# A change to a kernel

A Trainium2 kernel in Tile. Each change is traced through the code before it is run; then its result is given, and at the end why.

## The inputs

From the reference program:

~~~python
kernel_name = 'mk_gnn_preln_d2_gnn_r8_076e07'
~~~

The reference program's inputs, by name, type and shape:

~~~text
x: float32 [6250, 256]
src: int32 [100000]
dst: int32 [100000]
edge_type_6: int32 [100000]
node_type_3: int32 [6250]
L0_gnn_Wk: float32 [3, 256, 256]
L0_gnn_bk: float32 [3, 256]
L0_gnn_Wq: float32 [3, 256, 256]
L0_gnn_bq: float32 [3, 256]
L0_gnn_Wv: float32 [3, 256, 256]
L0_gnn_bv: float32 [3, 256]
L0_gnn_Wa: float32 [3, 256, 256]
L0_gnn_ba: float32 [3, 256]
L0_gnn_rel_pri: float32 [6, 4]
L0_gnn_rel_att: float32 [6, 4, 64, 64]
L0_gnn_rel_msg: float32 [6, 4, 64, 64]
L0_gnn_skip: float32 [3]
L0_gnn_ln_g: float32 [3, 256]
L0_gnn_ln_b: float32 [3, 256]
L1_gnn_W: float32 [256, 256]
L1_gnn_att_src: float32 [4, 64]
L1_gnn_att_dst: float32 [4, 64]
L1_gnn_bias: float32 [256]
L1_gnn_gamma: float32 [256]
L1_gnn_beta: float32 [256]
~~~

## The kernel

This version passes the check below. Parts that the changes do not touch are left out, as marked.

~~~python
# ... lines 1 to 4 stand in the diff
from concourse._compat import with_exitstack
from concourse.masks import make_identity
F32 = mybir.dt.float32
I32 = mybir.dt.int32
BF16 = mybir.dt.bfloat16
AF = mybir.ActivationFunctionType
OP = mybir.AluOpType
AX = mybir.AxisListType
PSUM = bass.MemoryType.PSUM
DRAM = bass.MemoryType.DRAM
P = 128
BIG = 3.0e38
FINITE = 2.9e38
# ... lines 18 to 48 left out
):
    nc = tc.nc
    N, D = x.shape
    E = src.shape[0]
    T = Wk.shape[0]
    R, H = rel_pri.shape
    DK = D // H
    FC = D // P
    BN = P - 2
    NB = -(-N // BN)
    LAST = N - (NB - 1) * BN
    NJ = 7
    WHOLE = E // (P * P)
    REST = E - WHOLE * P * P
    G = 32
    NT = WHOLE * P + P // 2
    EL = NT * P
    TC = NT // 8
    SC = P // H
    SL = EL // SC
    assert D == 256 and H == 4 and DK == 64 and R < 7 and N < 8191 - BN
    assert WHOLE + 1 == NJ and NB <= 50 and REST <= 14 * P and NT % G == 0 and TC <= P and SL * SC == EL
    pers = ctx.enter_context(tc.tile_pool(name="pers", bufs=1))
    dram = ctx.enter_context(tc.tile_pool(name="dram", bufs=1, space=DRAM))
    key_d = dram.tile([1, EL + 2], F32, name="key_d")
    dst_d = dram.tile([1, EL + 2], F32, name="dst_d")
    row_d = dram.tile([1, EL], BF16, name="row_d")
    prev_d = dram.tile([1, EL], F32, name="prev_d")
# ... lines 77 to 86 stand in the diff
    xw_d = dram.tile([N, H * XW], F32, name="xw_d")
    AV = D + 2
    def dap(t, offset, ap):
        a = t[:, :]
        return bass.AP(tensor=a.tensor, offset=a.offset + offset, ap=ap)
    def bcast(a, n, parts=P):
        return bass.AP(tensor=a.tensor, offset=a.offset, ap=[[0, parts], [1, n]])
    ident = pers.tile([P, P], F32, name="ident")
    make_identity(nc, ident)
    ones = pers.tile([P, P], F32, name="ones")
    nc.vector.memset(ones, 1.0)
    ipart_i = pers.tile([P, 1], I32, name="ipart_i")
    nc.gpsimd.iota(ipart_i, pattern=[[0, 1]], base=0, channel_multiplier=1)
    ipart = pers.tile([P, 1], F32, name="ipart")
    nc.vector.tensor_copy(ipart, ipart_i)
    ifree_i = pers.tile([P, P], I32, name="ifree_i")
    nc.gpsimd.iota(ifree_i, pattern=[[1, P]], base=0, channel_multiplier=0)
    ifree = pers.tile([P, P], F32, name="ifree")
# ... lines 105 to 112 stand in the diff
    nhas = pers.tile([P, NB], F32, name="nhas")
    rnrel = pers.tile([P, NB], F32, name="rnrel")
    alpha = pers.tile([P, NB], F32, name="alpha")
    nalpha = pers.tile([P, NB], F32, name="nalpha")
    def norm_stats(pool, a, tag):
        st = pool.tile([P, nc.vector.BN_STATS_DIM], F32, name="st_" + tag)
        nc.vector.bn_stats(out=st, in_=a)
        mv = pool.tile([P, nc.vector.BN_AGGR_DIM], F32, name="mv_" + tag)
        nc.vector.bn_aggr(out=mv, in_=st)
        rs = pool.tile([P, 1], F32, name="rs_" + tag)
        nc.scalar.activation(rs, mv[:, 1:2], AF.Sqrt, bias=eps_t)
        nc.vector.reciprocal(rs, rs)
# ... lines 125 to 133 left out
    def load_types(pool, b):
# ... lines 135 to 140 left out
        oh = pool.tile([T, P], F32, name="ntype_oh")
        nc.vector.tensor_scalar(oh, t[:T], ipart[:T], None, op0=OP.is_equal)
        return t, oh
    def by_type(pool, psum, a, nt, tag):
        ps = psum.tile([P, FC, P], F32, name="nps")
        for c in range(FC):
            nc.tensor.transpose(ps[:, c, :], a[:, c * P : (c + 1) * P], ident)
        m = pool.tile([P, T, FC, P], F32, name=tag)
        for t in range(T):
            nc.vector.scalar_tensor_tensor(
                m[:, t], nt[:, None, :].to_broadcast([P, FC, P]), float(t), ps, op0=OP.is_equal, op1=OP.mult
            )
        return m
    def linear_rows(ps, m, W, oh, bias):
        for t in range(T):
# ... lines 156 to 166 stand in the diff
        nwork = st.enter_context(tc.tile_pool(name="nwork", bufs=2))
        ps_t = st.enter_context(tc.tile_pool(name="ps_t", bufs=1, space=PSUM))
        ps_n = st.enter_context(tc.tile_pool(name="ps_n", bufs=6, space=PSUM))
        W = NJ * P
        RR = 50
        full_rest = REST // P
        def load_edges(a, fill, name):
            t = sbig.tile([P, NJ, P], I32, name=name, tag=name)
# ... lines 175 to 190 left out
        NONE = 8191
        dst_s = load_edges(dst, NONE, "dst_s")
        typ_s = load_edges(edge_type, 7, "typ_s")
        src_s = load_edges(src, 0, "src_s")
# ... lines 195 to 203 left out
        wq_s, wk_s, wv_s = load_w(nconst, Wq, "wq_s"), load_w(nconst, Wk, "wk_s"), load_w(nconst, Wv, "wv_s")
        bk_s, bq_s, bv_s = load_b(nconst, bk, "bk_s"), load_b(nconst, bq, "bq_s"), load_b(nconst, bv, "bv_s")
        ra_s = nconst.tile([P, FC, R, DK], F32, name="ra_s")
        rm_s = nconst.tile([P, FC, R, DK], F32, name="rm_s")
# ... lines 208 to 231 left out
        nt_c = ps_n.tile([P, NB], F32, name="nps")
# ... lines 233 to 237 left out
        for t in range(T):
            one = swork.tile([P, NB], F32, name="one")
# ... lines 240 to 245 left out
        def node_inputs(b):
            xb = xbuf[:, b % XB, :]
            load_rows(xb, x, b)
            nt, oh = load_types(nwork, b)
            mean, rs = norm_stats(nwork, xb, "n")
            hb = nwork.tile([P, D], F32, name="hb")
            nc.vector.tensor_scalar(hb, xb, mean, rs, op0=OP.subtract, op1=OP.mult)
            nc.scalar.activation(hb, hb, AF.Relu)
            store_rows(h_d, b, hb)
            return by_type(nwork, ps_n, hb, nt, "hm"), oh
# ... lines 256 to 264 stand in the diff
                    for t in range(T):
                        for c in range(FC):
                            nc.tensor.matmul(
                                tp[:, o, :], W[:, t, c, cols], m[:, t, c, :], start=(t == 0 and c == 0), stop=False
                            )
# ... lines 270 to 285 stand in the diff
            nc.vector.tensor_copy(dst_f, dst_s)
            past = sbig.tile([P, NB + 1], F32, name="past")
            flat = dst_f.rearrange("q j p -> q (j p)")
            for b in range(NB):
                if b % 2:
                    junk = sort_s[:, 0, :]
                    nc.vector.tensor_scalar(
                        junk, flat, float(b * BN), 0.0, op0=OP.is_ge, op1=OP.add, accum_out=past[:, b : b + 1]
                    )
                else:
                    junk = sort_s[:, 1, :]
                    edge = swork.tile([P, 1], F32, name="edge", bufs=4)
# ... lines 298 to 301 left out
            num_ps = ps_n.tile([NB, 2], F32, name="nps")
# ... lines 303 to 306 left out
            last = sbig.tile([NB, 1], F32, name="last")
# ... lines 308 to 321 left out
            B = [sort_s[:, i, :].rearrange("q (j p) -> q j p", p=P) for i in range(2)]
            A = [sort_s[:, 2, :], sbig.tile([P, W], F32, name="cols1", tag="cols1")]
            word = B[0].bitcast(I32)
# ... lines 325 to 336 left out
            gray_t = sbig.tile([P, W], I32, name="gray_t", tag="gray_t")
# ... lines 338 to 366 left out
                ps = ps_t.tile([P, 8 * P], F32, name="turn")
# ... lines 368 to 415 left out
            def node_in_block(o, d, b, r):
                nc.vector.scalar_tensor_tensor(o, b, -float(BN), d, op0=OP.mult, op1=OP.add)
                far = sbig.tile(list(o.shape), F32, name="far", tag="far")
                nc.vector.tensor_scalar(far, r, 7.0, 1000.0, op0=OP.is_equal, op1=OP.mult)
                nc.vector.tensor_tensor(o, o, far, op=OP.add)
                nc.vector.tensor_scalar(o, o, 1.0, 1000.0, op0=OP.add, op1=OP.min)
                return far
# ... lines 423 to 436 left out
            def store(d, o, t):
                v = t.rearrange("q (j p) -> q j p", p=P)
                nc.sync.dma_start(dap(d, o, [[P, P], [P * P, NJ - 1], [1, P]]), v[:, : NJ - 1, :])
                nc.sync.dma_start(dap(d, o + (NJ - 1) * P * P, [[P, P // 2], [1, P]]), v[: P // 2, NJ - 1, :])
            def load(t, d, o):
                v = t.rearrange("q (j p) -> q j p", p=P)
                nc.sync.dma_start(v[:, : NJ - 1, :], dap(d, o, [[P, P], [P * P, NJ - 1], [1, P]]))
                nc.sync.dma_start(v[: P // 2, NJ - 1, :], dap(d, o + (NJ - 1) * P * P, [[P, P // 2], [1, P]]))
            key_i = sbig.tile([P, W], I32, name="key_i", tag="dst_s")
            nc.vector.tensor_scalar(key_i, wr, 13, None, op0=OP.logical_shift_right)
            key_f = sbig.tile([P, W], F32, name="key_f", tag="typ_s")
            nc.vector.tensor_copy(key_f, key_i)
# ... lines 449 to 455 stand in the diff
            dlr = sbig.tile([P, W], F32, name="dlr", tag="gray_t")
            far = node_in_block(dlr, dr, block_of(dr, "br"), rr)
            nc.vector.scalar_tensor_tensor(drf, far, 16.0, dr, op0=OP.mult, op1=OP.add)
            store(dst_d, 1, drf)
            dlh = sbig.tile([P, W], BF16, name="dlh")
# ... lines 461 to 472 stand in the diff
                nc.vector.tensor_reduce(whole, other.rearrange("q (j p) -> q j p", p=P), AX.X, OP.min)
                nc.sync.dma_start(dap(wd, 0, [[1, P], [P, NJ - 1]]), whole[:, : NJ - 1])
                nc.sync.dma_start(dap(wd, (NJ - 1) * P, [[1, P // 2], [1, 1]]), whole[: P // 2, NJ - 1 :])
            dc = field(wc, 16, NONE, [P, NT], "dc", "dst_s")
# ... lines 477 to 483 stand in the diff
                yield
                ps = turn(lambda j: begins[:, i, j * P : (j + 1) * P])
                nc.vector.tensor_copy(start[:, :, i], ps[:, :NT])
        sort = sort_edges()
        ahead = node_inputs(0)
        for b in range(NB):
            next(sort, None)
            mine, ahead = ahead, node_inputs(b + 1) if b + 1 < NB else None
# ... lines 492 to 688 stand in the diff
        pp = st.enter_context(tc.tile_pool(name="e0p", bufs=8, space=PSUM))
        wa_s, ba_s = load_w(cst, Wa, "wa_s"), load_b(cst, ba, "ba_s")
        gb_s = cst.tile([T, 2, D], F32, name="gb_s")
        nc.scalar.dma_start(gb_s[:, 0, :], ln_g)
        nc.scalar.dma_start(gb_s[:, 1, :], ln_b)
        gw_s = cst.tile([P, FC, D], F32, name="gw_s")
        nc.scalar.dma_start(gw_s, gW.rearrange("(c p) o -> p c o", p=P))
        asd = cst.tile([P, 2, D], F32, name="asd")
        nc.scalar.dma_start(asd[:, 0, :], bcast(att_src, D))
        nc.scalar.dma_start(asd[:, 1, :], bcast(att_dst, D))
        a_sd = cst.tile([P, NB, 2, H], F32, name="a_sd")
# ... lines 700 to 704 left out
        def block(b):
# ... lines 706 to 708 left out
            nt, oh = load_types(wk, b)
# ... lines 710 to 714 left out
            tr = pp.tile([P, D], F32, name="nps")
            linear_rows(tr, m, wa_s, oh, ba_s)
            gb = pp.tile([P, 2, D], F32, name="nps")
# ... lines 718 to 738 left out
            hp = pp.tile([P, FC, P], F32, name="nps")
# ... lines 740 to 743 left out
            wp = pp.tile([P, D], F32, name="nps")
# ... lines 745 to 748 left out
            pr = wk.tile([P, 2, H, DK], F32, name="pr")
# ... lines 750 to 757 left out
        for b in range(NB + 3):
            if b < NB:
                parts.append(block(b))
            for p in parts[::-1]:
                next(p, None)
            parts = parts[-3:]
        es = cst.tile([P, NB, 2 * H], F32, name="es")
        nc.vector.tensor_copy(es[:, :, :H], a_sd[:, :, 1, :])
        nc.vector.tensor_add(es[:, :, H:], a_sd[:, :, 0, :], a_sd[:, :, 1, :])
        nc.vector.scalar_tensor_tensor(es[:, :, H:], es[:, :, H:], 0.2, es[:, :, H:], op0=OP.mult, op1=OP.max)
        for i in range(3):
# ... lines 769 to 776 stand in the diff
    nc.vector.memset(acc1, 0.0)
    with ExitStack() as st:
        C, GT = G, 4
        NC, GC = NT // C, C // GT
        cst = st.enter_context(tc.tile_pool(name="b1k", bufs=1))
        cp = st.enter_context(tc.tile_pool(name="b1c", bufs=2))
        op = st.enter_context(tc.tile_pool(name="b1o", bufs=1))
        rp = st.enter_context(tc.tile_pool(name="b1r", bufs=2 * GC + 3))
        wp = st.enter_context(tc.tile_pool(name="b1w", bufs=2))
        pa = st.enter_context(tc.tile_pool(name="b1a", bufs=1, space=PSUM))
        pt = st.enter_context(tc.tile_pool(name="b1t", bufs=2, space=PSUM))
        pp = st.enter_context(tc.tile_pool(name="b1p", bufs=4, space=PSUM))
        sel = cst.tile([P, 2, P], F32, name="sel")
        for i, (p, sign) in enumerate(((0, -1.0), (P - 1, 1.0))):
            at = cst.tile([P, 1], F32, name="at%d" % i)
# ... lines 792 to 796 left out
        fp = pt.tile([P, 2, NC], F32, name="turn")
# ... lines 798 to 811 left out
            g = groups[i] = rp.tile([P, GT, H, XW], F32, name="rows")
            for j in range(GT):
                gather(g[:, j].rearrange("p h e -> p (h e)"), xw_d, idx[:, i * GT + j, 1:2])
        def chain(c, res):
            tiles = slice(c * C, (c + 1) * C)
            oh = node_by_edge(op, c, BF16)
            rows = cp.tile([P, 2, P], F32, name="rows")
# ... lines 819 to 859 left out
            top = cp.tile([P, H, C], F32, name="top")
            nc.vector.tensor_max(top, e, ad[:, H:, :])
            x = pt.tile([P, P], F32, name="turn")
# ... lines 863 to 871 left out
                ps = pt.tile([1, H, C], F32, name="turn")
# ... lines 873 to 877 left out
                got = cp.tile([1, H, C + 1], F32, name="got")
                flat = lambda v: rev(v.rearrange("p h t -> p (h t)"))
                nc.vector.tensor_tensor_scan(flat(got), flat(whole[:, way]), flat(run), -BIG, OP.add, OP.max)
                into = cp.tile([1, H, C], F32, name="into")
# ... lines 882 to 884 left out
                cps = pt.tile([P, 1], F32, name="turn")
                nc.tensor.transpose(cps, into.rearrange("p h t -> p (h t)"), ident[0:1, 0:1])
                col = cp.tile([P, 1], F32, name="col")
# ... lines 888 to 892 left out
            x = pt.tile([P, P], F32, name="turn")
# ... lines 894 to 897 left out
            ex = cp.tile([P, 2, H, C], F32, name="ex")
# ... lines 899 to 902 left out
                ps = pt.tile([P, H], F32, name="turn")
                nc.tensor.matmul(ps, sel[:, 1, :], res["m"][:, :, C - 1], start=True, stop=False)
                nc.tensor.matmul(ps, sel[:, 0, :], m[:, :, 0], start=False, stop=True)
                scale = cp.tile([P, H], F32, name="scale")
# ... lines 907 to 911 left out
            ends = cp.tile([P, C, H, 2], F32, name="ends")
# ... lines 913 to 918 left out
        res = {}
        for i in range(2 * GC + 3):
            gather_group(i)
        for _ in chain(0, res):
# ... lines 923 to 942 left out
                wv = wp.tile([P, GT, H, AW], F32, name="wrows")
# ... lines 944 to 950 left out
                oh = wp.tile([P, GT, P], F32, name="ebn")
# ... lines 952 to 959 left out
                    ps = pp.tile([P, H, AW], F32, name="aps")
# ... lines 961 to 973 left out
    with ExitStack() as st:
        cst = st.enter_context(tc.tile_pool(name="e1c", bufs=1))
        wk = st.enter_context(tc.tile_pool(name="e1w", bufs=3))
        pp = st.enter_context(tc.tile_pool(name="e1p", bufs=1, space=PSUM))
# ... lines 978 to 994 left out
        den = cst.tile([P, NB, H], F32, name="den")
# ... lines 996 to 1013 left out
        nc.scalar.activation(mu, sum_ps, AF.Copy, scale=1.0 / N)
# ... lines 1015 to 1024 left out
        nc.scalar.activation(sc, var_ps, AF.Sqrt, bias=eps_t, scale=1.0 / N)
# ... lines 1026 to 1052 left out
_OUTS = [((6250, 256), "float32")]
def kernel(**inputs):
# ... lines 1055 to 1061 left out
    for name in _INS:
        a = _np.ascontiguousarray(inputs[name])
        arrays[f"in_{name}_dram"] = a
        args.append(nc.dram_tensor(f"in_{name}_dram", a.shape, _mybir.dt.from_np(a.dtype), kind="ExternalInput").ap())
    for i, (shape, dtype) in enumerate(_OUTS):
        dt = _mybir.dt.from_np(_np.dtype(dtype))
        args.append(nc.dram_tensor(f"out_{i}_dram", shape, dt, kind="ExternalOutput").ap())
# ... lines 1069 to 1071 left out
    got = tuple(r.results[0][f"out_{i}_dram"] for i in range(len(_OUTS)))
    return got[0]
~~~

## The check

Each version is built for the chip and then run in the instruction-level simulator with its race detector on. The run must end, and the outputs must be finite and agree with the reference within bounds. A version can fail by a data race, a semaphore race, a deadlock, NaN or inf, wrong values, a read of memory that it has not written, or a refusal by the build. The simulator fills memory that was never written with NaN and refuses most reads of bytes that still belong to an earlier tile. Tile gives a tile its slot at its first write; tiles of one tag take their slots in the order in which the code first writes them, while other ready work may be reordered; a deadlock over slots is found when the kernel is built.

## Change 1, to the kernel above

~~~diff
--- before.py
+++ after.py
@@ -1,4 +1,4 @@
-from contextlib import ExitStack, nullcontext
+from contextlib import ExitStack
 import concourse.bass as bass
 import concourse.tile as tile
 from concourse import mybir
@@ -77,10 +77,11 @@
     next_d = dram.tile([1, EL], F32, name="next_d")
     wprev_d = dram.tile([1, NT], F32, name="wprev_d")
     wnext_d = dram.tile([1, NT], F32, name="wnext_d")
-    att_d = dram.tile([H, EL], F32, name="att_d")
-    wgt_d = dram.tile([H, EL], F32, name="wgt_d")
-    krel_d = dram.tile([N * R, D], F32, name="krel_d")
-    vrel_d = dram.tile([N * R, D], F32, name="vrel_d")
+    prev0_d = dram.tile([1, EL], F32, name="prev0_d")
+    next0_d = dram.tile([1, EL], F32, name="next0_d")
+    wprev0_d = dram.tile([1, NT], F32, name="wprev0_d")
+    wnext0_d = dram.tile([1, NT], F32, name="wnext0_d")
+    kv_d = dram.tile([N * R, 2 * D], F32, name="kv_d")
     h_d = dram.tile([N, D], F32, name="h_d")
     r_d = dram.tile([N, D], F32, name="r_d")
     XW = DK + 1
@@ -105,8 +106,9 @@
     nc.vector.tensor_copy(ifree, ifree_i)
     eps_t = pers.tile([P, 1], F32, name="eps_t")
     nc.vector.memset(eps_t, EPS)
-    dl = pers.tile([P, NT], F32, name="dl")
-    start = pers.tile([P, NT, 2], F32, name="start")
+    dl = pers.tile([P, NT], BF16, name="dl")
+    same = pers.tile([P, NT], F32, name="same")
+    start = pers.tile([P, NT, 2], BF16, name="start")
     blk = pers.tile([1, NT], I32, name="blk")
     idx = pers.tile([P, NT, 2], I32, name="idx")
     has = pers.tile([P, NB], F32, name="has")
@@ -156,11 +158,19 @@
             for c in range(FC):
                 nc.tensor.matmul(ps, m[:, t, c, :], W[:, t, c, :], start=(t == 0 and c == 0), stop=False)
         nc.tensor.matmul(ps, oh, bias, start=False, stop=True)
-    scorep = tc.tile_pool(name="scorep", bufs=1)
-    scores = scorep.__enter__()
-    qpool = tc.tile_pool(name="qpool", bufs=1)
-    q_all = qpool.__enter__().tile([P, NB, D], F32, name="q_all")
+    qapool = tc.tile_pool(name="qapool", bufs=1)
+    QA = qapool.__enter__().tile([P, NB + 1, AV], F32, name="QA")
+    nc.vector.memset(QA[:, 0, :D], 0.0)
+    nc.vector.memset(QA[:, :, D:], 0.0)
+    l0p = tc.tile_pool(name="l0p", bufs=1)
+    l0c = l0p.__enter__()
+    dl0 = l0c.tile([P, NT], BF16, name="dl0")
+    C = G
+    NC = NT // C
+    cont = l0c.tile([P, NC], F32, name="cont")
+    target = l0c.tile([P, NC], F32, name="target")
     with ExitStack() as st:
+        scores = st.enter_context(tc.tile_pool(name="scorep", bufs=1))
         sbig = st.enter_context(tc.tile_pool(name="sbig", bufs=1))
         swork = st.enter_context(tc.tile_pool(name="swork", bufs=2))
         nconst = st.enter_context(tc.tile_pool(name="nconst", bufs=1))
@@ -256,9 +266,10 @@
         def node_block(b, m, oh):
             qp = ps_n.tile([P, D], F32, name="nps")
             linear_rows(qp, m, wq_s, oh, bq_s)
-            nc.scalar.copy(q_all[:, b, :], qp)
+            nc.scalar.copy(QA[:, b + 1, :D], qp)
             n = rows_of(b)
-            for W, bias, A, table, name in ((wk_s, bk_s, ra_s, krel_d, "k"), (wv_s, bv_s, rm_s, vrel_d, "v")):
+            rel = nwork.tile([P, R, 2, H, DK], F32, name="rel")
+            for i, (W, bias, A, name) in enumerate(((wk_s, bk_s, ra_s, "k"), (wv_s, bv_s, rm_s, "v"))):
                 tp = ps_n.tile([P, FC, P], F32, name="nps")
                 for o in range(FC):
                     cols = slice(o * P, (o + 1) * P)
@@ -270,16 +281,15 @@
                     nc.tensor.matmul(tp[:, o, :], bias[:, cols], oh, start=False, stop=True)
                 ts = nwork.tile([P, FC, P], F32, name=name + "T")
                 nc.scalar.copy(ts, tp)
-                rel = nwork.tile([P, R, H, DK], F32, name=name + "rel")
                 for h in range(H):
                     rows = slice((h % 2) * DK, (h % 2 + 1) * DK)
                     rp = ps_n.tile([P, R, DK], F32, name="nps")
                     nc.tensor.matmul(rp, ts[rows, h // 2, :], A[rows, h // 2], start=True, stop=True)
-                    nc.scalar.copy(rel[:, :, h, :], rp)
-                nc.sync.dma_start(
-                    table[b * BN * R : (b * BN + n) * R, :].rearrange("(n r) d -> n (r d)", r=R),
-                    rel[1 : n + 1].rearrange("p r h e -> p (r h e)"),
-                )
+                    nc.scalar.copy(rel[:, :, i, h, :], rp)
+            nc.sync.dma_start(
+                kv_d[b * BN * R : (b * BN + n) * R, :].rearrange("(n r) d -> n (r d)", r=R),
+                rel[1 : n + 1].rearrange("p r i h e -> p (r i h e)"),
+            )
         def sort_edges():
             sort_s = scores.tile([P, 3, W], F32, name="sort_s", tag="scores")
             dst_f = sbig.tile([P, NJ, P], F32, name="dst_f", tag="dst_f")
@@ -449,7 +459,6 @@
             store(key_d, 1, key_f)
             other = sbig.tile([P, W], F32, name="other", tag="src_s")
             nc.vector.memset(other, 0.0)
-            load(other, key_d, 0)
             dr = field(wr, 16, NONE, [P, W], "dr", "dst_f")
             drf = sbig.tile([P, W], F32, name="drf", tag="cols1")
             rr = field(wr, 13, 7, [P, W], "rr", "tile_no")
@@ -461,12 +470,16 @@
             nc.vector.tensor_copy(dlh, dlr)
             store(row_d, 0, dlh)
             begins = sbig.tile([P, 2, W], F32, name="begins")
-            nc.vector.tensor_tensor(begins[:, 0, :], key_f, other, op=OP.not_equal)
-            for i, (d, wd) in enumerate(((prev_d, wprev_d), (next_d, wnext_d))):
-                load(other, dst_d, 2 * i)
-                nc.vector.tensor_tensor(other, drf, other, op=OP.is_equal)
-                if i == 0:
-                    nc.vector.tensor_scalar(begins[:, 1, :], other, -1.0, 1.0, op0=OP.mult, op1=OP.add)
+            for i, (ids, mine, o, d, wd) in enumerate((
+                (key_d, key_f, 0, prev0_d, wprev0_d),
+                (key_d, key_f, 2, next0_d, wnext0_d),
+                (dst_d, drf, 0, prev_d, wprev_d),
+                (dst_d, drf, 2, next_d, wnext_d),
+            )):
+                load(other, ids, o)
+                nc.vector.tensor_tensor(other, mine, other, op=OP.is_equal)
+                if o == 0:
+                    nc.vector.tensor_scalar(begins[:, i // 2, :], other, -1.0, 1.0, op0=OP.mult, op1=OP.add)
                 nc.vector.tensor_scalar(other, other, 1.0, BIG, op0=OP.subtract, op1=OP.mult)
                 store(d, 0, other)
                 whole = sbig.tile([P, NJ], F32, name="whole%d" % i)
@@ -477,7 +490,37 @@
             rc = field(wc, 13, 7, [P, NT], "rc", "tile_no")
             bc = block_of(dc, "bc")
             nc.vector.tensor_copy(blk, bc[0:1])
-            node_in_block(dl, dc, bc, rc)
+            nc.vector.memset(same[:, 0:1], 0.0)
+            nc.vector.tensor_tensor(same[:, 1:], bc[:, 1:], bc[:, : NT - 1], op=OP.is_equal)
+            keyc = sbig.tile([P, NT], F32, name="keyc", tag="src_s")
+            nc.vector.scalar_tensor_tensor(keyc, dc, 8.0, rc, op0=OP.mult, op1=OP.add)
+            dlf = sbig.tile([P, NT], F32, name="dlf", tag="gray_t")
+            node_in_block(dlf, dc, bc, rc)
+            nc.vector.tensor_copy(dl, dlf)
+            ends_in = sbig.tile([P, 3, NC], F32, name="ends_in")
+            nc.vector.tensor_copy(ends_in[:, 0, :], keyc[:, 0:NT:C])
+            nc.vector.tensor_copy(ends_in[:, 1, :], keyc[:, C - 1 : NT : C])
+            nc.vector.tensor_copy(ends_in[:, 2, :], dlf[:, C - 1 : NT : C])
+            ends_ps = ps_n.tile([P, 3, NC], F32, name="nps")
+            for i, p in enumerate((0, P - 1, P - 1)):
+                nc.tensor.matmul(
+                    ends_ps[:, i, :], ident[:, p : p + 1].to_broadcast([P, P]), ends_in[:, i, :], start=True, stop=True
+                )
+            ends = sbig.tile([P, 3, NC], F32, name="ends")
+            nc.vector.tensor_copy(ends, ends_ps)
+            nc.vector.memset(cont, 0.0)
+            nc.vector.tensor_tensor(cont[:, 1:], ends[:, 0, 1:], ends[:, 1, : NC - 1], op=OP.is_equal)
+            nc.vector.tensor_tensor(target, ends[:, 0, :], ends[:, 1, :], op=OP.is_equal)
+            nc.vector.tensor_tensor(target, target, cont, op=OP.mult)
+            nc.vector.memset(target[:, NC - 1 :], 0.0)
+            nc.vector.tensor_scalar(target, target, -1.0, 1.0, op0=OP.mult, op1=OP.add)
+            nc.vector.tensor_tensor(target[:, 1:], target[:, 1:], ends[:, 2, : NC - 1], op=OP.mult)
+            of_chunk = keyc[:, : NT - C].rearrange("p (c t) -> p c t", t=C)
+            nc.vector.tensor_tensor(
+                of_chunk, of_chunk, ends[:, 1, : NC - 1, None].to_broadcast([P, NC - 1, C]), op=OP.not_equal
+            )
+            nc.vector.memset(keyc[:, NT - C :], 1.0)
+            nc.vector.tensor_tensor(dl0, keyc, dlf, op=OP.mult)
             nc.vector.tensor_scalar(idx[:, :, 1], wc, NONE, None, op0=OP.bitwise_and)
             nc.vector.scalar_tensor_tensor(idx[:, :, 0], idx[:, :, 1], float(R), rc, op0=OP.mult, op1=OP.add)
             for i in range(2):
@@ -492,197 +535,328 @@
             node_block(b, *mine)
         for _ in sort:
             pass
-    att = scores.tile([P, NT, H], F32, name="att", tag="scores")
     def node_by_edge(pool, c, dtype=F32):
         a = pool.tile([P, G, P], BF16, name="nbe")
         nc.sync.dma_start(a.rearrange("p g e -> p (g e)"), dap(row_d, c * G * P, [[0, P], [1, G * P]]))
         o = a if dtype == BF16 else pool.tile([P, G, P], dtype, name="nbe_oh")
         nc.vector.tensor_scalar(o, a, ipart, None, op0=OP.is_equal)
         return o
-    def from_block(ps, oh, table, t, done):
-        after = tc.issue_after(done[-8]) if len(done) >= 8 else nullcontext()
-        with after:
-            b = nc.tensor.value_load(blk[0:1, t : t + 1], min_val=0, max_val=NB - 1)
-        rows = table[:, bass.ds(b, 1), :].rearrange("p a d -> p (a d)")
-        done.append(nc.tensor.matmul(ps, oh, rows, start=True, stop=True).ins)
     def gather(to, table, index):
         nc.gpsimd.indirect_dma_start(
             out=to, out_offset=None, in_=table[:, :], in_offset=bass.IndirectOffsetOnAxis(ap=index, axis=0)
         )
-    def to_rows(work, psum, a, d):
-        for c in range(8):
-            ps = psum.tile([TC, H, P], F32, name="tps")
-            for h in range(H):
-                nc.tensor.transpose(ps[:, h, :], a[:, c * TC : (c + 1) * TC, h], ident)
-            s = work.tile([TC, H, P], F32, name="trow")
-            nc.scalar.copy(s, ps)
-            nc.sync.dma_start(dap(d, c * TC * P, [[P, TC], [EL, H], [1, P]]), s)
-    def from_rows(work, psum, d, a):
-        for c in range(8):
-            s = work.tile([TC, H, P], F32, name="trow")
-            nc.sync.dma_start(s, dap(d, c * TC * P, [[P, TC], [EL, H], [1, P]]))
-            ps = psum.tile([P, H, TC], F32, name="tps")
-            for h in range(H):
-                nc.tensor.transpose(ps[:, h, :], s[:, h, :], ident[:TC, :TC])
-            nc.scalar.copy(a[:, c * TC : (c + 1) * TC, :].rearrange("p t h -> p h t"), ps)
-    class Segments:
-        def __init__(self, big, small, psum, ids):
-            self.big, self.small, self.psum = big, small, psum
-            key = self.load(ids, 1, "sc0")
-            other = self.load(ids, 0, "sc1")
-            self.eqp = big.tile([P, SL], F32, name="sc2")
-            nc.vector.tensor_tensor(self.eqp, key, other, op=OP.is_equal)
-            other = self.load(ids, 2, "sc1")
-            self.eqn = big.tile([P, SL], F32, name="sc3")
-            nc.vector.tensor_tensor(self.eqn, key, other, op=OP.is_equal)
-            whole = small.tile([P, 1], F32, name="whole")
-            nc.vector.tensor_tensor(whole, key[:, 0:1], key[:, SL - 1 : SL], op=OP.is_equal)
-            self.flags = small.tile([P, 2], F32, name="flags")
-            nc.vector.tensor_mul(self.flags[:, 0:1], whole, self.eqp[:, 0:1])
-            nc.vector.tensor_mul(self.flags[:, 1:2], whole, self.eqn[:, SL - 1 : SL])
-        def load(self, ids, shift, name):
-            t = self.big.tile([P, SL], F32, name=name)
-            for h in range(H):
-                nc.sync.dma_start(t[h * SC : (h + 1) * SC], dap(ids, shift, [[SL, SC], [1, SL]]))
-            return t
-        def neg(self, eq, name):
-            t = self.big.tile([P, SL], F32, name=name)
-            nc.vector.tensor_scalar(t, eq, 1.0, BIG, op0=OP.subtract, op1=OP.mult)
-            return t
-        def scan(self, o, keep, a, back, op0, op1, start):
-            rev = (lambda v: v[:, ::-1]) if back else (lambda v: v)
-            nc.vector.tensor_tensor_scan(rev(o), rev(keep), rev(a), start, op0, op1)
-            end = 0 if back else SL - 1
-            pair = self.small.tile([P, 2], F32, name="pair")
-            nc.vector.tensor_copy(pair[:, 0:1], o[:, end : end + 1])
-            flag = self.flags[:, 1:2] if back else self.flags[:, 0:1]
-            if op0 == OP.add:
-                nc.vector.tensor_scalar(pair[:, 1:2], flag, 1.0, BIG, op0=OP.subtract, op1=OP.mult)
-            else:
-                nc.vector.tensor_copy(pair[:, 1:2], flag)
-            ps = self.psum.tile([1, 2, P], F32, name="cps")
-            for i in range(2):
-                nc.tensor.transpose(ps[:, i, :], pair[:, i : i + 1], ident)
-            row = self.small.tile([1, 2, P], F32, name="crow")
-            nc.vector.tensor_copy(row, ps)
-            got = self.small.tile([1, P], F32, name="cgot")
-            nc.vector.tensor_tensor_scan(
-                rev(got), rev(row[:, 1, :]), rev(row[:, 0, :]), start, op0, OP.max if op1 == OP.max else OP.add
+    with ExitStack() as st:
+        GT = 4
+        NL, L = 12, 6
+        cst = st.enter_context(tc.tile_pool(name="a0k", bufs=1))
+        cp = st.enter_context(tc.tile_pool(name="a0c", bufs=1))
+        op = st.enter_context(tc.tile_pool(name="a0o", bufs=2))
+        wp = st.enter_context(tc.tile_pool(name="a0w", bufs=2))
+        pq = st.enter_context(tc.tile_pool(name="a0q", bufs=2, space=PSUM))
+        pt = st.enter_context(tc.tile_pool(name="a0t", bufs=3, space=PSUM))
+        pp = st.enter_context(tc.tile_pool(name="a0p", bufs=3, space=PSUM))
+        ring = cst.tile([P, NL, L + 1, D], F32, name="ring")
+        def slot(t):
+            return L - 1 - (t // NL) % L
+        gathered, scored, used = [0], [0], [0]
+        def gather_more():
+            while gathered[0] < NT:
+                t = gathered[0]
+                if t - NL >= scored[0] or t - NL * (L - 1) >= used[0]:
+                    return
+                gather(
+                    ring[:, t % NL, slot(t) : slot(t) + 2, :].rearrange("p a d -> p (a d)"), kv_d, idx[:, t, 0:1]
+                )
+                gathered[0] += 1
+        def ordered(ins, mine, others):
+            tc.declare_no_dep(ins.ins, group=others, reason="the TensorE reads q before it makes the sums")
+            tc.add_to_no_dep_group(mine, ins.ins)
+        top_row = cst.tile([P, 1], F32, name="top_row")
+        keep = cst.tile([P, 1], F32, name="keep")
+        nc.vector.tensor_scalar(top_row, ipart, 0.0, None, op0=OP.is_equal)
+        nc.vector.tensor_scalar(keep, top_row, -1.0, 1.0, op0=OP.mult, op1=OP.add)
+        run_m = cst.tile([1, 2, H, C], F32, name="run_m")
+        run_s = cst.tile([1, 2, H, C], F32, name="run_s")
+        whole = cst.tile([1, 2, H, C], F32, name="whole")
+        nc.vector.memset(run_m, -BIG)
+        nc.vector.memset(whole, -BIG)
+        nc.vector.memset(run_s, 0.0)
+        wend_m = cst.tile([1, NC], F32, name="wend_m")
+        nc.sync.dma_start(wend_m, dap(wprev0_d, C - 1, [[0, 1], [C, NC]]))
+        wend_s = cst.tile([1, NC], F32, name="wend_s")
+        nc.scalar.activation(wend_s, wend_m, AF.Exp)
+        def flat(v, back):
+            v = v.rearrange("p h t -> p (h t)")
+            return v[:, ::-1] if back else v
+        def chain(c, res):
+            keeps = cp.tile([P, 2, P], F32, name="keeps", bufs=2)
+            for i, (d, wd) in enumerate(((prev0_d, wprev0_d), (next0_d, wnext0_d))):
+                for h in range(H):
+                    nc.sync.dma_start(keeps[h * C : (h + 1) * C, i, :], dap(d, c * C * P, [[P, C], [1, P]]))
+                nc.sync.dma_start(
+                    whole[:, i, :, 1 - i : C - i], dap(wd, c * C + i, [[0, 1], [0, H], [1, C - 1]])
+                )
+            keeps_s = cp.tile([P, 2, P], F32, name="keeps_s")
+            nc.scalar.activation(keeps_s, keeps, AF.Exp)
+            whole_s = cp.tile([1, 2, H, C], F32, name="whole_s")
+            nc.scalar.activation(whole_s, whole, AF.Exp)
+            att = cp.tile([P, H, C], F32, name="att", bufs=2)
+            for k in range(0, C, 8):
+                t0 = c * C + k
+                oh = []
+                for i in range(0, 8, GT):
+                    near = op.tile([P, GT, P], BF16, name="near")
+                    nc.sync.dma_start(
+                        near.rearrange("p g e -> p (g e)"), dap(row_d, (t0 + i) * P, [[0, P], [1, GT * P]])
+                    )
+                    oh.append(op.tile([P, GT, P], F32, name="nbe"))
+                    nc.vector.tensor_scalar(oh[-1], near, ipart, None, op0=OP.is_equal)
+                _, bs = nc.values_load_multi_w_load_instructions(
+                    blk[0:1, t0 : t0 + 8],
+                    engines=[mybir.EngineType.PE],
+                    min_val=0,
+                    max_val=NB - 1,
+                    skip_runtime_bounds_check_because="blk is at most NB - 1",
+                )
+                for j in range(0, 8, 2):
+                    t = t0 + j
+                    qe = pq.tile([P, 2, D], F32, name="qe")
+                    for i in range(2):
+                        ordered(
+                            nc.tensor.matmul(
+                                qe[:, i, :],
+                                oh[j // GT][:, j % GT + i, :],
+                                QA[:, 1:, :D][:, bass.ds(bs[j + i], 1), :].rearrange("p a d -> p (a d)"),
+                                start=True,
+                                stop=True,
+                            ),
+                            "q",
+                            "sums",
+                        )
+                    pr = wp.tile([P, 2, H, DK], F32, name="pr")
+                    lane = t % NL
+                    nc.vector.tensor_tensor(
+                        pr.rearrange("p t h e -> p t (h e)"), ring[:, lane : lane + 2, slot(t), :], qe, op=OP.mult
+                    )
+                    nc.vector.tensor_reduce(
+                        att[:, :, k + j : k + j + 2].rearrange("p h t -> p t h"), pr, AX.X, OP.add
+                    )
+                    scored[0] = t + 2
+                    gather_more()
+                    yield
+            x = pt.tile([P, P], F32, name="turn")
+            nc.tensor.transpose(x, att.rearrange("p h t -> p (h t)"), ident)
+            yield
+            a = cp.tile([P, P], F32, name="a")
+            nc.scalar.copy(a, x)
+            yield
+            def scans(a, flags, whole, run, op0, op1, init, late):
+                rev = lambda v, back: v[:, ::-1] if back else v
+                one = [cp.tile([P, P], F32, name="one%d" % i) for i in range(2)]
+                for i in range(2):
+                    nc.vector.tensor_tensor_scan(rev(one[i], i), rev(flags[:, i, :], i), rev(a, i), init, op0, op1)
+                yield
+                ps = pt.tile([1, 2, H, C], F32, name="turn")
+                for i in range(2):
+                    nc.tensor.transpose(
+                        ps[:, i].rearrange("p h t -> p (h t)"), one[i][:, 0:1] if i else one[i][:, P - 1 : P], ident
+                    )
+                late()
+                yield
+                for i in range(2):
+                    nc.scalar.copy(run[:, i, :, 1 - i : C - i], ps[:, i, :, i : C - 1 + i])
+                last = cp.tile([1, H], F32, name="last")
+                nc.scalar.copy(last, ps[:, 0, :, C - 1])
+                yield
+                into = cp.tile([1, 2, H, C], F32, name="into")
+                for i in range(2):
+                    nc.vector.tensor_tensor_scan(
+                        flat(into[:, i], i), flat(whole[:, i], i), flat(run[:, i], i), init, op0, op1
+                    )
+                yield
+                cps = pt.tile([P, 2], F32, name="turn")
+                for i in range(2):
+                    nc.tensor.transpose(
+                        cps[:, i : i + 1], into[:, i].rearrange("p h t -> p (h t)"), ident[0:1, 0:1]
+                    )
+                end = cp.tile([1, H], F32, name="end" + op0.name, bufs=2)
+                wend = (wend_m if op0 == OP.add else wend_s)[:, c : c + 1]
+                nc.vector.scalar_tensor_tensor(end, into[:, 0, :, C - 1], wend, last, op0=op0, op1=op1)
+                yield
+                col = cp.tile([P, 2], F32, name="col")
+                nc.scalar.copy(col, cps)
+                yield
+                both = [cp.tile([P, P], F32, name="both%d" % i) for i in range(2)]
+                for i in range(2):
+                    nc.vector.tensor_tensor_scan(
+                        rev(both[i], i), rev(flags[:, i, :], i), rev(a, i), col[:, i : i + 1], op0, op1
+                    )
+                return both, end
+            def hand_on_maximum():
+                if c:
+                    nc.vector.tensor_copy(run_m[:, 0, :, 0], before["max"])
+            before = dict(res)
+            both, top = yield from scans(a, keeps, whole, run_m, OP.add, OP.max, -BIG, hand_on_maximum)
+            m = cp.tile([P, P], F32, name="m")
+            nc.vector.tensor_max(m, both[0], both[1])
+            nc.vector.tensor_scalar(m, m, -FINITE, FINITE, op0=OP.max, op1=OP.min)
+            ex = cp.tile([P, P], F32, name="ex")
+            nc.vector.tensor_sub(ex, a, m)
+            yield
+            nc.scalar.activation(ex, ex, AF.Exp)
+            carry = None
+            if c:
+                mps = pt.tile([1, H, C], F32, name="turn")
+                nc.tensor.transpose(mps.rearrange("p h t -> p (h t)"), m[:, 0:1], ident)
+                yield
+                carry = cp.tile([1, H], F32, name="carry")
+                nc.vector.tensor_tensor(carry, before["max"], mps[:, :, 0], op=OP.subtract)
+                nc.scalar.activation(carry, carry, AF.Exp, scale=cont[0:1, c : c + 1])
+            def hand_on_sum():
+                if c:
+                    nc.vector.tensor_tensor(carry, carry, before["sum"], op=OP.mult)
+                    nc.vector.tensor_copy(run_s[:, 0, :, 0], carry)
+            yield
+            both, total = yield from scans(ex, keeps_s, whole_s, run_s, OP.mult, OP.add, 0.0, hand_on_sum)
+            den = cp.tile([P, P], F32, name="den")
+            nc.vector.tensor_sub(den, both[1], ex)
+            nc.vector.tensor_add(den, den, both[0])
+            w = cp.tile([P, P], F32, name="w")
+            nc.vector.reciprocal(w, den)
+            if c:
+                dps = pt.tile([1, H, C], F32, name="turn")
+                nc.tensor.transpose(dps.rearrange("p h t -> p (h t)"), w[:, 0:1], ident)
+            yield
+            nc.vector.tensor_mul(w, w, ex)
+            yield
+            x = pt.tile([P, P], F32, name="turn")
+            nc.tensor.transpose(x, w, ident)
+            if c:
+                nc.vector.tensor_tensor(carry, carry, dps[:, :, 0], op=OP.mult)
+                nc.vector.tensor_scalar(carry, carry, 1.0, cont[0:1, c : c + 1], op0=OP.subtract, op1=OP.mult)
+            yield
+            wt = cp.tile([P, H, C], F32, name="wt", bufs=2)
+            nc.scalar.copy(wt, x.rearrange("p (h t) -> p h t", h=H))
+            res["max"], res["sum"], res["w"] = top, total, wt
+            if c:
+                fps = pt.tile([P, H], F32, name="turn")
+                nc.tensor.matmul(fps, ones[0:1, :], carry, start=True, stop=True)
+                factor = cp.tile([P, H], F32, name="factor", bufs=2)
+                nc.scalar.activation(factor, fps, AF.Identity, bias=ones[:, 0:1])
+                res["factor"] = factor
+        state = {"hot": None, "regs": {}}
+        def one_hots(t):
+            o = wp.tile([P, GT, P], F32, name="ebn")
+            nc.vector.tensor_tensor(
+                o,
+                ifree[:, None, :].to_broadcast([P, GT, P]),
+                dl0[:, t : t + GT, None].to_broadcast([P, GT, P]),
+                op=OP.is_equal,
             )
-            into = self.small.tile([1, P], F32, name="cinto")
-            nc.vector.memset(into, 0.0)
-            if back:
-                nc.vector.tensor_copy(into[:, : P - 1], got[:, 1:])
-            else:
-                nc.vector.tensor_copy(into[:, 1:], got[:, : P - 1])
-            cp = self.psum.tile([P, 1], F32, name="cps")
-            nc.tensor.transpose(cp, into, ident[0:1, 0:1])
-            col = self.small.tile([P, 1], F32, name="ccol")
-            nc.vector.tensor_copy(col, cp)
-            nc.vector.tensor_tensor_scan(rev(o), rev(keep), rev(a), col, op0, op1)
-        def maximum(self, a):
-            f = self.big.tile([P, SL], F32, name="sc4")
-            self.scan(f, self.neg(self.eqp, "sc1"), a, False, OP.add, OP.max, -BIG)
-            m = self.big.tile([P, SL], F32, name="sc5")
-            self.scan(m, self.neg(self.eqn, "sc1"), f, True, OP.add, OP.max, -BIG)
-            return m
-        def total(self, a):
-            f = self.big.tile([P, SL], F32, name="sc4")
-            self.scan(f, self.eqp, a, False, OP.mult, OP.add, 0.0)
-            u = self.big.tile([P, SL], F32, name="sc1")
-            nc.vector.scalar_tensor_tensor(u, self.eqn, 1.0, f, op0=OP.subtract, op1=OP.mult)
-            s = self.big.tile([P, SL], F32, name="sc5")
-            self.scan(s, self.eqn, u, True, OP.mult, OP.subtract, 0.0)
-            return s
-    def load_scan(big, d, name):
-        t = big.tile([P, SL], F32, name=name)
-        nc.sync.dma_start(t, dap(d, 0, [[SL, P], [1, SL]]))
-        return t
-    def store_scan(d, t):
-        nc.sync.dma_start(dap(d, 0, [[SL, P], [1, SL]]), t)
-    def aggregate(table, word, w, extra, acc, width, name):
-        with ExitStack() as st:
-            gp = st.enter_context(tc.tile_pool(name=name + "g", bufs=6))
-            wp = st.enter_context(tc.tile_pool(name=name + "w", bufs=4))
-            pp = st.enter_context(tc.tile_pool(name=name + "p", bufs=8, space=PSUM))
-            for t in range(0, NT, 2):
-                if t % 8 == 0:
-                    _, block_of = nc.values_load_multi_w_load_instructions(
+            return o
+        def bulk(c, w, factor):
+            wvs, sums = {}, {}
+            hot = {}
+            def weigh(j):
+                t = c * C + j
+                if j % GT == 0:
+                    wvs[j // GT] = wp.tile([P, GT, AV], F32, name="wrows")
+                    nc.scalar.copy(wvs[j // GT][:, :, D:], start[:, t : t + GT, :])
+                wv = wvs[j // GT]
+                v = ring[:, t % NL, slot(t) + 1, :]
+                for h in range(H):
+                    cols = slice(h * DK, (h + 1) * DK)
+                    nc.scalar.activation(wv[:, j % GT, cols], v[:, cols], AF.Copy, scale=w[:, h, j : j + 1])
+                used[0] = t + 1
+                gather_more()
+            def add(j):
+                t = c * C + j
+                a = QA[:, bass.ds(state["regs"][t], 1), :].rearrange("p a d -> p (a d)")
+                ordered(
+                    nc.vector.scalar_tensor_tensor(a, a, same[:, t : t + 1], sums.pop(j), op0=OP.mult, op1=OP.add),
+                    "sums",
+                    "q",
+                )
+                del state["regs"][t]
+            weigh(0)
+            weigh(1)
+            hot[0] = one_hots(c * C)
+            if c:
+                t = c * C - 1
+                _, (at,) = nc.values_load_multi_w_load_instructions(
+                    blk[0:1, t : t + 1],
+                    engines=[mybir.EngineType.PE, mybir.EngineType.DVE],
+                    min_val=0,
+                    max_val=NB - 1,
+                    skip_runtime_bounds_check_because="blk is at most NB - 1",
+                )
+                move = wp.tile([P, P], F32, name="move", bufs=1)
+                nc.vector.tensor_scalar(
+                    move, ifree, target[:, c : c + 1], top_row, op0=OP.is_equal, op1=OP.mult
+                )
+                a = QA[:, bass.ds(at, 1), :].rearrange("p a d -> p (a d)")
+                ps = pp.tile([P, AV], F32, name="aps")
+                nc.tensor.matmul(ps, move, a, start=True, stop=True)
+                yield
+                moved = wp.tile([P, AV], F32, name="moved", bufs=1)
+                nc.vector.tensor_tensor(
+                    moved[:, :D].rearrange("p (h e) -> p h e", h=H),
+                    ps[:, :D].rearrange("p (h e) -> p h e", h=H),
+                    factor[:, :, None].to_broadcast([P, H, DK]),
+                    op=OP.mult,
+                )
+                nc.scalar.copy(moved[:, D:], ps[:, D:])
+                ordered(
+                    nc.vector.scalar_tensor_tensor(a, a, keep, moved, op0=OP.mult, op1=OP.add), "sums", "q"
+                )
+                yield
+            for j in range(C):
+                t = c * C + j
+                if j % 8 == 0:
+                    _, bs = nc.values_load_multi_w_load_instructions(
                         blk[0:1, t : t + 8],
                         engines=[mybir.EngineType.DVE],
                         min_val=0,
                         max_val=NB - 1,
                         skip_runtime_bounds_check_because="blk is at most NB - 1",
                     )
-                g = gp.tile([P, 2, D], F32, name="rows")
-                for i in range(2):
-                    gather(g[:, i, :], table, idx[:, t + i, word : word + 1])
-                wv = wp.tile([P, 2, width], F32, name="wrows")
-                nc.scalar.copy(wv[:, :, D:], extra[:, t : t + 2, :])
-                for i in range(2):
-                    nc.vector.tensor_tensor(
-                        wv[:, i, :D].rearrange("p (h e) -> p h e", h=H),
-                        g[:, i, :].rearrange("p (h e) -> p h e", h=H),
-                        w[:, t + i, :, None].to_broadcast([P, H, DK]),
-                        op=OP.mult,
-                    )
-                for i in range(2):
-                    oh = wp.tile([P, P], F32, name="ebn")
-                    nc.vector.tensor_scalar(oh, ifree, dl[:, t + i : t + i + 1], None, op0=OP.is_equal)
-                    ps = pp.tile([P, width], F32, name="aps")
-                    nc.tensor.matmul(ps, oh, wv[:, i, :], start=True, stop=True)
-                    a = acc[:, bass.ds(block_of[t % 8 + i], 1), :].rearrange("p a d -> p (a d)")
-                    nc.vector.tensor_tensor(a, a, ps, op=OP.add)
-    with ExitStack() as st:
-        cp = st.enter_context(tc.tile_pool(name="a0c", bufs=2))
-        gp = st.enter_context(tc.tile_pool(name="a0g", bufs=8))
-        wp = st.enter_context(tc.tile_pool(name="a0w", bufs=3))
-        pp = st.enter_context(tc.tile_pool(name="a0p", bufs=4, space=PSUM))
-        done = []
-        for c in range(NT // G):
-            oh = node_by_edge(cp, c)
-            for j in range(0, G, 2):
-                t = c * G + j
-                kr = gp.tile([P, 2, D], F32, name="kr")
-                qe = pp.tile([P, 2, D], F32, name="qe")
-                for i in range(2):
-                    gather(kr[:, i, :], krel_d, idx[:, t + i, 0:1])
-                    from_block(qe[:, i, :], oh[:, j + i, :], q_all, t + i, done)
-                pr = wp.tile([P, 2 * H, DK], F32, name="pr")
-                nc.vector.tensor_tensor(
-                    pr.rearrange("p h e -> p (h e)"), kr.rearrange("p t d -> p (t d)"),
-                    qe.rearrange("p t d -> p (t d)"), op=OP.mult,
-                )
-                nc.vector.tensor_reduce(att[:, t : t + 2, :].rearrange("p t h -> p (t h)"), pr, AX.X, OP.add)
-    qpool.__exit__(None, None, None)
-    with ExitStack() as st:
-        big = st.enter_context(tc.tile_pool(name="m0b", bufs=1))
-        small = st.enter_context(tc.tile_pool(name="m0s", bufs=2))
-        psum = st.enter_context(tc.tile_pool(name="m0p", bufs=3, space=PSUM))
-        to_rows(small, psum, att, att_d)
-        seg = Segments(big, small, psum, key_d)
-        a = load_scan(big, att_d, "sc6")
-        m = seg.maximum(a)
-        fin = big.tile([P, SL], F32, name="sc1")
-        nc.vector.tensor_scalar(fin, m, -FINITE, FINITE, op0=OP.max, op1=OP.min)
-        nc.vector.tensor_tensor(m, m, fin, op=OP.is_equal)
-        nc.vector.tensor_mul(m, m, fin)
-        nc.vector.tensor_sub(a, a, m)
-        nc.scalar.activation(a, a, AF.Exp)
-        s = seg.total(a)
-        nc.vector.reciprocal(s, s)
-        nc.vector.tensor_mul(a, a, s)
-        store_scan(wgt_d, a)
-        from_rows(small, psum, wgt_d, att)
+                    for i in range(8):
+                        state["regs"][t + i] = bs[i]
+                if j + 2 < C:
+                    weigh(j + 2)
+                if j % GT == 2 and j + 2 < C:
+                    hot[j // GT + 1] = one_hots(t + 2)
+                ps = sums[j] = pp.tile([P, AV], F32, name="aps")
+                nc.tensor.matmul(
+                    ps, hot[j // GT][:, j % GT, :], wvs[j // GT][:, j % GT, :], start=True, stop=True
+                )
+                if j % 8 != 0 and j:
+                    add(j - 1)
+                if j % 8 == 7:
+                    add(j)
+                yield
+        res = {}
+        gather_more()
+        for _ in chain(0, res):
+            pass
+        for c in range(NC):
+            todo = bulk(c, res["w"], res.get("factor"))
+            ahead = chain(c + 1, res) if c + 1 < NC else iter(())
+            for k in range(C // 2):
+                next(ahead, None)
+                if k in (1, 3) or k % 2 and k > 4:
+                    next(todo, None)
+            for _ in todo:
+                next(ahead, None)
+            for _ in ahead:
+                pass
+    acc0 = QA[:, :NB, :]
     adst = pers.tile([P, NB, 3, 2 * H], BF16, name="adst")
-    acc0p = tc.tile_pool(name="acc0p", bufs=1)
-    acc0 = acc0p.__enter__().tile([P, NB, AV], F32, name="acc0")
-    nc.vector.memset(acc0, 0.0)
-    aggregate(vrel_d, 0, att, start, acc0, AV, "b0")
     nc.vector.tensor_scalar(has, acc0[:, :, D + 1], 0.0, None, op0=OP.is_gt)
     nc.vector.tensor_scalar(nhas, acc0[:, :, D + 1], 0.0, None, op0=OP.is_equal)
     nc.vector.tensor_scalar(rnrel, acc0[:, :, D], 1.0, None, op0=OP.max)
     nc.vector.reciprocal(rnrel, rnrel)
+    nc.vector.tensor_mul(rnrel, rnrel, has)
     with ExitStack() as st:
         cst = st.enter_context(tc.tile_pool(name="e0c", bufs=1))
         wk = st.enter_context(tc.tile_pool(name="e0w", bufs=3))
@@ -769,8 +943,8 @@
             nc.vector.tensor_copy(adst[:, :, i, :], es)
             if i < 2:
                 nc.vector.tensor_tensor(es, es, adst[:, :, i, :], op=OP.subtract)
-    acc0p.__exit__(None, None, None)
-    scorep.__exit__(None, None, None)
+    l0p.__exit__(None, None, None)
+    qapool.__exit__(None, None, None)
     AW = DK + 2
     l1c = ctx.enter_context(tc.tile_pool(name="l1", bufs=1))
     acc1 = l1c.tile([P, NB, H, AW], F32, name="acc1")
~~~

### Trace

1. The hunks, in order.
- Import and DRAM: `nullcontext`, `att_d` and `wgt_d` go. `krel_d` and `vrel_d` merge into `kv_d` [N·R, 512]. Four flag tables (`prev0_d` and the rest) are added.
- `pers`: `dl` and `start` become BF16, and `same` is new.
- `QA` [128, 51, 258] replaces `q_all` and `acc0`. `l0p` holds `dl0`, `cont`, `target`. `scorep` moves inside `st`.
- `node_block`: q goes to `QA[:, b + 1, :D]`, with one `rel` tile and one DMA.
- `sort_edges`: four flag passes, then `same`, `keyc` (tag `src_s`), `dlf` (tag `gray_t`), `ends_ps` (tag `nps`).
- Layer 0 becomes `ring`, `chain` and `bulk`, with PSUM pools `pq`, `pt`, `pp` and `declare_no_dep` on `QA`.
- `rnrel` is multiplied by `has`, and the pool exits are renamed.

2. Constants and space. N = 6250, NB = 50, NT = 6·128 + 64 = 832, C = 32, NC = 26. PSUM: `qe` is 2048 B, `turn` at most 1024 B, `aps` 1032 B, one bank each, so 2 + 3 + 3 = 8 banks.
SBUF per partition in the new phase: `QA` 52,632; `cst` about 89,400 (`ring` is 12·7·1024 = 86,016); `wp` 17,992; `op` 6,144; `cp` about 12,050; `l0c` about 1,900; `pers` about 23,900. The sum is about 204,000 B. The Trainium skill, "SBUF — State Buffer", gives about 208 KiB usable (212,992 B), which leaves nearly 9 KB.

3. First writes. Does `load(other, key_d, 2)` read unwritten bytes? It reaches index EL + 1. `store(key_d, 1, key_f)` covers 1..EL. The lines that write the two end words are left out; the load now happens earlier than the removed `self.load(ids, 2, "sc1")` did.
`run_m`, `run_s` and `whole` are memset whole. `QA[:, 0, :D]` and `QA[:, :, D:]` are memset, and rows 1..50 come from `node_block`. `wend_m` reads up to index 31 + 25·32 = 831 of 832. `keyc` and `dlf` take their tags after the last reads of `other` and `dlr`.

4. The ring. `slot(t)` = 5 − (t // 12) % 6, with K in the slot and V in the slot above. Round 0 writes 5,6. Round 1 writes 4,5, over round 0's K (tile t − 12). Round 5 writes 0,1. Round 6 writes 5,6, over the V of t − 60 and t − 72. The guard `t - NL >= scored[0] or t - NL * (L - 1) >= used[0]` covers both cases.
Is each gather traced before its read? At step k, `chain(c + 1)` reads up to tile 32c + 33 + 2k, so `used` must reach 32c + 2k − 26. That is +2 at k = 14 and +4 at k = 15. For c ≥ 1, `used` is +2 after k = 1, +3 after k = 5 and +4 after k = 7; c = 0 runs faster still. t is even and NL is 12, so `lane : lane + 2` stays in one round. All accesses are static slices of one tile, so Tile tracks them.

5. The removed dependences on `QA`. Sums of block b overwrite `QA[b]`, which holds q of block b − 1. Can a q matmul still be reading it? `add(j)` reads `sums.pop(j)` and so waits for that matmul. That matmul needs `wt` of chunk c, which needs every `att` of chunk c and, through `before`, of earlier chunks. The Trainium skill, "PSUM — Partial Sum Buffer", states that matmuls start and complete in program order, so the earlier q reads are complete.
Chunk c + 1 runs alongside, but with sorted edges its blocks are ≥ b and it reads `QA[:, 1:]`, rows ≥ b + 1. The rows are disjoint. The `move` matmul is not wrapped in `ordered` and keeps its dependences. The write after it needs `moved`, which comes from that matmul.

6. Scans. Forward, `run[0][t]` is the end value of tile t − 1 and `whole[0][t]` is `wprev0_d[c*C + t - 1]`. Column 0 keeps −BIG and resets at each head. Backward mirrors this, with column 31 untouched. −BIG + −BIG overflows inside the add, but the max with a finite `run`, `last` or `a` follows in the same instruction, so no inf is stored. Exp of the flags gives 1 or 0.
With `cont` = 0, `carry` = 1·sum, and the first edge's flag 0 discards it. With `cont` = 1, m ≥ `before["max"]`, so the exponent is ≤ 0. `den` = forward + backward − `ex` includes the carry and is positive.

7. Staging in row 0. `dl0` is 0 for edges that carry the chunk's last key, and nodes occupy rows 1..126. `bulk(c)` moves row 0 of block `at` to `target`, scaled by 1 + cont·(carry/den − 1). The two count columns move unscaled. `target` is 0 only when the whole chunk continues the key, and never for c = 25, where `keyc` is set to 1. A filler's row number is 1000, exact in BF16, so `move` is all zero and the row is dropped. `same` = 0 on a block's first tile multiplies finite q by zero. An empty block keeps stale q, and the new `tensor_mul(rnrel, rnrel, has)` zeroes its scale.

8. Slots. `aps` has 3: j = 1 adds 0, j = 7 adds 6 and 7, j = 8 adds none, j = 9 adds 8, so at most two are live. `wrows` and `ebn` have 2 each, and group 2 is taken at j = 6, after the matmuls of j = 0..3. `wt`, `factor` and both `end` tags have 2, enough for one chunk of overlap. `bulk`'s arguments are bound before `chain(c + 1)` changes `res`. `turn` holds at most `dps` and `x` together, with 3 slots. No cycle forms.

9. Operands. The three `ends_ps` matmuls and the two `qe` matmuls each set `start=True` in one bank on disjoint columns; that clears bits, not data, and nothing accumulates. Each VectorE instruction has at most one PSUM input. `move` takes two F32 pointer scalars. VectorE and ScalarE both read the `aps` bank for `moved`, and Tile serializes such a pair. In the new layer 0 phase GpSimd touches only `ring`, `idx` and DRAM.
The layer 1 lines that read BF16 `dl` and `start` are left out. The Trainium skill does not say whether a broadcast stationary operand is accepted, nor how many registers TensorE can hold now that the `issue_after` throttle is gone.

10. Weighing. No printed line leads to a certain fault. The riskiest new access is the VectorE write to `QA` with its dependence on the q reads removed. It is closed by `sums.pop(j)` as an input of that write, and by the one-row shift `QA[:, 1:, :D]`. What remains open is a refusal at build (registers, the broadcast operand, BF16 `dl`, the space margin), then a race report on `QA`. The version is expected to pass.

Verdict before the run: it passes the check (chance of passing: 60 in 100).

### Result

The version passed the check. It also gave the right result on a Trainium2 chip.

## Why change 1 passed

A near version failed with a data race:

~~~text
RaceCondition: Single-core race (core 0)
READ(QA_105) without proper synchronization with prior op WRITE(QA_105) which is DVE instruction #991, but this READ is only synchronized with DVE instructions through #989.
[cut]
~~~

From that version to this one (the hunks that bear on the fault; one other is left out):

~~~diff
--- before.py
+++ after.py
@@ -569,7 +569,7 @@
                 )
                 gathered[0] += 1
-        def ordered(ins):
-            tc.declare_no_dep(ins.ins, group="blocks", reason="the TensorE reads q before it makes the sums")
-            tc.add_to_no_dep_group("blocks", ins.ins)
+        def ordered(ins, mine, others):
+            tc.declare_no_dep(ins.ins, group=others, reason="the TensorE reads q before it makes the sums")
+            tc.add_to_no_dep_group(mine, ins.ins)
         top_row = cst.tile([P, 1], F32, name="top_row")
         keep = cst.tile([P, 1], F32, name="keep")
@@ -630,5 +630,7 @@
                                 start=True,
                                 stop=True,
-                            )
+                            ),
+                            "q",
+                            "sums",
                         )
                     pr = wp.tile([P, 2, H, DK], F32, name="pr")
@@ -772,5 +774,7 @@
                 a = QA[:, bass.ds(state["regs"][t], 1), :].rearrange("p a d -> p (a d)")
                 ordered(
-                    nc.vector.scalar_tensor_tensor(a, a, same[:, t : t + 1], sums.pop(j), op0=OP.mult, op1=OP.add)
+                    nc.vector.scalar_tensor_tensor(a, a, same[:, t : t + 1], sums.pop(j), op0=OP.mult, op1=OP.add),
+                    "sums",
+                    "q",
                 )
                 del state["regs"][t]
@@ -803,5 +807,7 @@
                 )
                 nc.scalar.copy(moved[:, D:], ps[:, D:])
-                ordered(nc.vector.scalar_tensor_tensor(a, a, keep, moved, op0=OP.mult, op1=OP.add))
+                ordered(
+                    nc.vector.scalar_tensor_tensor(a, a, keep, moved, op0=OP.mult, op1=OP.add), "sums", "q"
+                )
                 yield
             for j in range(C):
~~~

The fragile place is `QA`, addressed by register rows, where `ordered` removes tracked dependences. `add(j)` reads and rewrites `a`, and consecutive tiles mostly share a block, so each `add` needs the previous result. At `j % 8 == 7` the code issues `add(j - 1)` and `add(j)` with nothing between them.

The line that keeps this right is `tc.declare_no_dep(ins.ins, group=others, ...)`. A "sums" write is freed only from "q" reads, so the edges among the sums stay.

The near version put everything in one group, "blocks", which also freed the sums from each other. Its message shows a read of `QA_105` ordered only through DVE #989, after a write by #991. The reader is not named. It is likely a later `add` or the `moved` update, because the q-against-sums edges are dropped in the passing version too.

The deciding rule comes from the Trainium skill, "VectorE: DVE Perf Modes": queue order and DRAIN do not make a same-engine read-after-write safe. The near version on a chip: not run.

The edges that remain dropped are closed by data. `sums.pop(j)` depends on `wt`, hence on the earlier q matmuls, and the q reads that run alongside go through `QA[:, 1:, :D]`, above the rows being summed.

The trace in hindsight. Step 5 decided the forecast, for q reads against sums only. It never tested one `add` against the next, the pair the near version likely broke, although step 8 listed "j = 7 adds 6 and 7". Step 10 therefore omits the two-group `ordered` among its closing lines.

Step 3 rested on left-out lines for the end words of `key_d`, step 9 on left-out layer 1 lines. The pass settles those and the doubts on registers, the broadcast operand, BF16 `dl` and `start`, and space.

To carry over. When a change declares dependences away by group on a tile that is updated in place, list every pair the group frees, write against later read on the same engine included. Check that successive VectorE read-modify-writes of one row still keep their tracked edge.
